# A change to a kernel

A Trainium2 kernel in raw Bass. Each change is traced through the code before it is run; then its result is given, and at the end why.

## The inputs

From the reference program:

~~~python
kernel_name = 'mk_early_fusion_embed_d1_tok_img256_r4_d7008b'
~~~

The reference program's inputs, by name, type and shape:

~~~text
x: float32 [4, 1, 224, 224]
x_txt: int32 [4, 32]
L0_tok_pe_w: float32 [64, 1, 4, 4]
L0_tok_pe_b: float32 [64]
L0_tok_pe_ng: float32 [64]
L0_tok_pe_nb: float32 [64]
L0_tok_n1g: float32 [2, 64]
L0_tok_n1b: float32 [2, 64]
L0_tok_qkv_w: float32 [2, 192, 64]
L0_tok_qkv_b: float32 [2, 192]
L0_tok_rpb: float32 [2, 169, 8]
L0_tok_proj_w: float32 [2, 64, 64]
L0_tok_proj_b: float32 [2, 64]
L0_tok_n2g: float32 [2, 64]
L0_tok_n2b: float32 [2, 64]
L0_tok_w1: float32 [2, 256, 64]
L0_tok_b1: float32 [2, 256]
L0_tok_w2: float32 [2, 64, 256]
L0_tok_b2: float32 [2, 64]
L0_txt_emb: float32 [64, 128]
L0_txt_ln_g: float32 [12, 128]
L0_txt_ln_b: float32 [12, 128]
L0_txt_W: float32 [12, 128, 256]
L0_txt_norm_g: float32 [128]
L0_txt_norm_b: float32 [128]
L0_attn_in_proj_w: float32 [256, 64]
L0_attn_in_proj_b: float32 [256]
L0_attn_conv_w: float32 [128, 4]
L0_attn_conv_b: float32 [128]
L0_attn_x_proj_w: float32 [48, 128]
L0_attn_dt_proj_w: float32 [128, 16]
L0_attn_dt_proj_b: float32 [128]
L0_attn_A_log: float32 [128, 16]
L0_attn_D_ssm: float32 [128]
L0_attn_out_proj_w: float32 [64, 128]
L0_attn_out_proj_b: float32 [64]
L0_attn_ln1_g: float32 [64]
L0_attn_ln1_b: float32 [64]
L0_attn_fc1_w: float32 [256, 64]
L0_attn_fc1_b: float32 [256]
L0_attn_fc2_w: float32 [64, 256]
L0_attn_fc2_b: float32 [64]
L0_attn_ln2_g: float32 [64]
L0_attn_ln2_b: float32 [64]
L0_ffn_Wg: float32 [64, 8]
L0_ffn_bg: float32 [8]
L0_ffn_W1: float32 [8, 64, 128]
L0_ffn_b1: float32 [8, 128]
L0_ffn_W2: float32 [8, 128, 64]
L0_ffn_b2: float32 [8, 64]
~~~

## The kernel

This version passes the check below. Parts that the changes do not touch are left out, as marked.

~~~python
import concourse.bass as bass
from concourse import mybir
from contextlib import ExitStack
FP32 = mybir.dt.float32
BF16 = mybir.dt.bfloat16
I32 = mybir.dt.int32
ALU = mybir.AluOpType
ACT = mybir.ActivationFunctionType
AX = mybir.AxisListType
P = 128
C = 64
SIDE = 56
IMG = SIDE * SIDE
TXT = 32
L = IMG + TXT
COLS = 2 * L
CH = 396
# ... lines 18 to 30 left out
NS = 16
DTR = 16
NCB = L // CH
# ... lines 34 to 40 left out
CREDIT = 32
# ... lines 42 to 64 left out
    def sb(self, ctx, name, shape, dt=FP32):
        return ctx.enter_context(self.nc.sbuf_tensor(name, shape, dt))
    def ps(self, ctx, name, shape, dt=FP32):
# ... lines 68 to 70 left out
    before = core.passes.get("loads", 0)
# ... lines 72 to 82 left out
def layer_norm(core, src, dst, gamma=None, beta=None, plus=None):
# ... lines 84 to 94 left out
    with ExitStack() as ctx:
# ... lines 96 to 105 left out
        with nc.Block() as block:
            @block.tensor
            def _(pe):
                def body(i):
                    for j in range(U):
                        c = i * U + j
                        pe.wait_ge(centred, CREDIT + B + c + 1 - U)
                        pe.matmul(mean[:, j, :CH], core.ones64[:, :], cols(src, i, j),
                                  start=True, stop=True).then_inc(mean_mm, 1)
                    for j in range(U):
                        c = i * U + j
                        pe.wait_ge(squared, CREDIT + B + c + 1)
                        pe.wait_ge(logged, CREDIT + B + c + 1 - U)
                        pe.matmul(var[:, j, :CH], core.ones64[:, :], sq[:, j, :],
                                  start=True, stop=True).then_inc(var_mm, 1)
                peeled(pe, NCH // U, body)
            @block.vector
            def _(dve):
                def body(i):
                    for j in range(U):
                        c = i * U + j
                        dve.wait_ge(mean_mm, CREDIT + B + c + 1)
                        dve.wait_ge(squared, CREDIT + B + c + 1 - U)
                        dve.wait_ge(scaled, CREDIT + B + c + 1 - U)
                        dve.tensor_tensor(xc[:, j, :], cols(src, i, j), mean[:, j, :CH],
                                          ALU.subtract).then_inc(centred, 1)
                    for j in range(U):
                        c = i * U + j
                        dve.wait_ge(rstd, CREDIT + B + c + 1)
                        dve.tensor_tensor(sc[:, j, :] if affine else cols(dst, i, j), xc[:, j, :],
                                          rs[:, j, :], ALU.mult).then_inc(scaled, 1)
                    for j in range(U if affine else 0):
                        c = i * U + j
                        dve.wait_ge(scaled, CREDIT + B + c + 1)
                        if plus is not None:
                            dve.wait_ge(added, CREDIT + added_before + c + 1 - U)
                        dve.tensor_scalar(out[:, j, :] if plus is not None else cols(dst, i, j),
                                          sc[:, j, :], gamma, beta, ALU.mult, ALU.add).then_inc(normed, 1)
# ... lines 144 to 147 left out
            def _(act):
                act.preload_act_table_set(LN_EXP)
                def body(i):
                    for j in range(U):
                        c = i * U + j
                        act.wait_ge(centred, CREDIT + B + c + 1)
                        act.wait_ge(var_mm, CREDIT + B + c + 1 - U)
                        act.activation(sq[:, j, :], xc[:, j, :], ACT.Square).then_inc(squared, 1)
                    for j in range(U):
                        c = i * U + j
                        act.wait_ge(var_mm, CREDIT + B + c + 1)
                        act.wait_ge(rstd, CREDIT + B + c + 1 - U)
                        act.activation(lg[:, j, :], var[:, j, :CH], ACT.Ln,
                                       bias=core.eps[:, :]).then_inc(logged, 1)
                    for j in range(U):
                        c = i * U + j
                        act.wait_ge(logged, CREDIT + B + c + 1)
                        act.wait_ge(scaled, CREDIT + B + c + 1 - U)
                        act.activation(rs[:, j, :], lg[:, j, :], ACT.Exp, scale=-0.5).then_inc(rstd, 1)
                peeled(act, NCH // U, body)
            if plus is not None:
                @block.gpsimd
                def _(pool):
                    def body(i):
                        for j in range(U):
                            c = i * U + j
                            pool.wait_ge(normed, CREDIT + B + c + 1)
                            pool.tensor_tensor(cols(plus, i, j), cols(plus, i, j), out[:, j, :],
                                               ALU.add).then_inc(added, 1)
                    peeled(pool, NCH // U, body)
def mlp(core, src, w1, b1, w2, b2, dst, residual, outer_gelu):
# ... lines 179 to 183 left out
    with ExitStack() as ctx:
# ... lines 185 to 190 left out
        with nc.Block() as block:
            @block.tensor
            def _(pe):
                def body(i):
                    for j in range(2):
                        c = i * 2 + j
                        def first(h):
                            pe.wait_ge(gelued, CREDIT + 4 * B + c * 4 + h + 1 - 4)
                            pe.matmul(up[:, h, :CH], w1[:, h, :], cols(src, i, j),
                                      start=True, stop=True).then_inc(up_mm, 1)
                        def second(h):
                            pe.wait_ge(gelued, CREDIT + 4 * B + c * 4 + h + 1)
                            if h == 0:
                                pe.wait_ge(closed if outer_gelu else written, CREDIT + (core.closed_before if outer_gelu else B) + c + 1 - 2)
                            m = pe.matmul(down[:, j, :CH], w2[:, h, :], hid[:, h, :],
                                          start=(h == 0), stop=(h == 3))
                            if h == 3:
                                m.then_inc(down_mm, 1)
                        for step, h in ((first, 0), (first, 1), (first, 2), (second, 0),
                                        (first, 3), (second, 1), (second, 2), (second, 3)):
                            step(h)
                peeled(pe, NCH // 2, body)
            @block.scalar
            def _(act):
                act.preload_act_table(ACT.Gelu)
                def body(i):
                    for j in range(2):
                        c = i * 2 + j
                        for h in range(4):
                            act.wait_ge(up_mm, CREDIT + 4 * B + c * 4 + h + 1)
                            act.wait_ge(down_mm, CREDIT + B + c)
                            act.activation(hid[:, h, :], up[:, h, :CH], ACT.Gelu,
                                           bias=b1[:, h:h + 1]).then_inc(gelued, 1)
                        if outer_gelu:
                            act.wait_ge(down_mm, CREDIT + B + c + 1)
                            act.wait_ge(written, CREDIT + B + c + 1 - 2)
                            act.activation(out[:, j, :], down[:, j, :CH], ACT.Gelu, bias=b2).then_inc(closed, 1)
                peeled(act, NCH // 2, body)
            @block.vector
            def _(dve):
                def body(i):
                    for j in range(2):
                        c = i * 2 + j
                        if outer_gelu:
                            dve.wait_ge(closed, CREDIT + core.closed_before + c + 1)
                            dve.tensor_tensor(cols(dst, i, j), cols(residual, i, j), out[:, j, :],
                                              ALU.add).then_inc(written, 1)
                        else:
                            dve.wait_ge(down_mm, CREDIT + B + c + 1)
                            dve.scalar_tensor_tensor(out=cols(dst, i, j), in0=down[:, j, :CH], scalar=b2,
                                                     in1=cols(residual, i, j), op0=ALU.add,
                                                     op1=ALU.add).then_inc(written, 1)
# ... lines 243 to 245 left out
def patch_embed(core, x, pe_w, pe_b, dst):
# ... lines 247 to 249 left out
    with ExitStack() as ctx:
        pix = core.sb(ctx, "pe_pix", [8, 2, SIDE, 4 * SIDE])
        acc = core.ps(ctx, "pe_acc", [P, 4, 512])
        with nc.Block() as block:
# ... lines 254 to 260 left out
            def _(pe):
                for b2 in range(2):
                    pe.wait_ge(pix_in, 16 * 4)
                    def body(i):
                        for j in range(4):
                            c = b2 * NW + i * 4 + j
                            pe.wait_ge(conv_out, CREDIT + c + 1 - 4)
                            for kw in range(4):
                                m = pe.matmul(acc[:, j, :ROW], pe_w[:, kw, :],
                                              pix[:, b2, bass.ds((i * 4 + j) * WS, WS), kw::4],
                                              start=(kw == 0), stop=(kw == 3))
                            m.then_inc(conv_mm, 1)
                    peeled(pe, NW // 4, body)
            @block.scalar
            def _(act):
                act.preload_act_table_set(LN_EXP)
                for b2 in range(2):
                    def body(i):
                        for j in range(4):
                            c = b2 * NW + i * 4 + j
                            act.wait_ge(conv_mm, CREDIT + c + 1)
                            act.activation(dst[:, bass.ds(b2 * L + (i * 4 + j) * ROW, ROW)], acc[:, j, :ROW],
                                           ACT.Identity, bias=pe_b).then_inc(conv_out, 1)
# ... lines 284 to 305 left out
def attention(core, xn, x, p, shifted):
# ... lines 307 to 318 left out
    with ExitStack() as ctx:
        def sb(name, shape, dt=FP32):
            return core.sb(ctx, f"at{blk}_{name}", shape, dt)
# ... lines 322 to 357 left out
        with nc.Block() as block:
            @block.gpsimd
            def _(pool):
                def stage(k, j, c):
                    pool.wait_ge(v_mm, CREDIT + BC + c + 1 - 2)
                    for part in window_parts(shifted, j, k):
                        last = pool.tensor_copy(window_view(xw[:, j, :], part), image_view(xn, j, part))
                    last.then_inc(staged, 1)
                def residual(k, j, c):
                    pool.wait_ge(proj_out, CREDIT + BC + c + 1)
                    for part in window_parts(shifted, j, k):
                        v = image_view(x, j, part)
                        last = pool.tensor_tensor(v, v, window_view(po[:, j, :], part), ALU.add)
                    last.then_inc(resid, 1)
                def normalise(g, buf):
                    pool.wait_ge(inverted, CREDIT + BQ + g + 1)
                    pr = e[:, buf].rearrange("p w (h m) -> p (w h) m", m=WN)
                    pool.tensor_tensor(pr, pr, rc[:, buf % 2, :].unsqueeze(2).to_broadcast([P, 2 * NH, WN]),
                                       ALU.mult).then_inc(probs, 1)
                def mask_heads(j, c, q):
# ... lines 378 to 381 left out
                    pool.tensor_tensor(km[:, j, 2 * q:2 * q + 2, :].rearrange("p w (h m) -> p w h m", m=WN),
# ... lines 383 to 385 left out
                                       ALU.mult).then_inc(k_masked, 1)
# ... lines 387 to 512 left out
            def _(act):
# ... lines 514 to 524 left out
                def exponential(c, q):
                    g = c * 4 + q
                    act.wait_ge(centred, CREDIT + BQ + g + 1)
                    act.activation(e[:, q], e[:, q], ACT.Exp).then_inc(exped, 1)
                def pt_copy(c, q, w):
# ... lines 530 to 532 left out
                    act.activation(pt[:, w, :], tp[0:2 * WN, :], ACT.Copy).then_inc(t_out, 1)
# ... lines 534 to 570 left out
            def _(dve):
                def q_copies(j, c):
                    dve.wait_ge(q_mm, CREDIT + BC + c + 1)
                    dve.wait_ge(s_mm, CREDIT + BQ + 4 * (c - 1))
                    for half in range(2):
                        rows = slice(64 * half, 64 * half + 64)
                        m = dve.tensor_scalar(qd[rows, j, :, 64 * half:64 * half + WN],
                                              gp[rows, :ROW].rearrange("p (w n) -> p w n", n=WN),
                                              p["bq"][rows, :], HD ** -0.5, ALU.add, ALU.mult)
                    m.then_inc(q_out, 1)
                def vt_copy(j, c, half_row):
                    dve.wait_ge(vt_mm, CREDIT + 2 * (BC + c) + half_row + 1)
                    dve.wait_ge(pv_mm, CREDIT + 8 * (BC + c - 1))
                    dve.tensor_tensor(vb[:, j, 4 * half_row:4 * half_row + 4, :, 0:2 * HD],
                                      gp[0:2 * WN, :].rearrange("p (w h d) -> p w h d", w=4, d=2 * HD),
                                      core.paritymask.rearrange("p (h d) -> p h d", d=2 * HD).unsqueeze(1)
                                      .to_broadcast([2 * WN, 4, NH, 2 * HD]), ALU.mult).then_inc(vt_out, 1)
                def add_bias(k, c, q):
                    g = c * 4 + q
                    sc = scores[:, q % 2, :, :NH * WN]
                    kind = (3 if isinstance(k, int) and k == NW - 1 else 0) + (1 if q == 3 else 0) if shifted else 0
# ... lines 592 to 633 left out
def text_tokens(core, tokens, txt_w, emb_vd, emb_dv, final_gb, logits):
# ... lines 635 to 640 left out
    with ExitStack() as ctx:
        def sb(name, shape, dt=FP32):
            return core.sb(ctx, f"tx_{name}", shape, dt)
# ... lines 644 to 649 left out
        with nc.Block() as block:
            @block.sync
            def _(sp):
                sp.dma_start(tok_i[:, :], tokens).then_inc(tok_in, 16)
                def body(i):
                    for j in range(2):
                        l = i * 2 + j
                        sp.wait_ge(step, CREDIT + (l - 2) * STEPS + GATES)
                        sp.dma_start(w[:, j, :], txt_w[bass.ds(l, 1)].rearrange("o p n -> p (o n)")).then_inc(weights[j], 16)
                peeled(sp, TL // 2, body)
            @block.tensor
            def _(pe):
# ... lines 662 to 667 left out
                def body(i):
                    for j in range(2):
                        l = i * 2 + j
                        base = l * STEPS
                        pe.wait_ge(step, CREDIT + base)
                        if isinstance(l, int) and l == 0:
                            pe.wait_ge(start, CREDIT + 4)
                        normal(base)
                        pe.wait_ge(weights[j], CREDIT + (i + 1) * 16)
                        pe.wait_ge(step, CREDIT + base + AFFINE)
                        pe.matmul(gates[:, 0:TT], w[:, j, 0:TD], h[:, :], start=True, stop=True)
                        pe.matmul(gates[:, TT:2 * TT], w[:, j, TD:2 * TD], h[:, :], start=True,
                                  stop=True).then_inc(step, 1)
                peeled(pe, TL // 2, body)
# ... lines 682 to 689 left out
            def _(act):
                act.preload_act_table_set(LN_EXP)
                def normal(base):
# ... lines 693 to 697 left out
                    act.activation(rs[:, :], lg[:, :], ACT.Exp, scale=-0.5).then_inc(step, 1)
                def body(l):
                    base = l * STEPS
                    normal(base)
                    act.wait_ge(step, CREDIT + base + GATES)
                    act.activation(ex[:, 0:2 * TT], gates[:, 0:2 * TT], ACT.Exp, scale=-1.0)
                    act.activation(ex[:, 2 * TT:3 * TT], gates[:, TT:2 * TT], ACT.Exp).then_inc(step, 1)
                peeled(act, TL, body)
                normal(TL * STEPS)
                act.wait_ge(final, CREDIT + 1)
                act.activation(logits, out[:, :2 * TXT].rearrange("p (b t) -> p b t", t=TXT), ACT.Copy).then_inc(final, 1)
            @block.vector
            def _(dve):
# ... lines 711 to 716 left out
                def normal(base, gamma, beta):
# ... lines 718 to 720 left out
                    dve.tensor_tensor(sc[:, :], xc[:, :], rs[:, :], ALU.mult).then_inc(step, 1)
                    dve.wait_ge(step, CREDIT + base + SCALE)
                    dve.tensor_scalar(h[:, :], sc[:, :], gamma, beta, ALU.mult, ALU.add).then_inc(step, 1)
                def body(i):
                    for j in range(2):
# ... lines 726 to 739 left out
                        dve.tensor_tensor(inp[:, :], cand[:, :], ex[:, TT:2 * TT], ALU.mult).then_inc(step, 1)
                        dve.wait_ge(step, CREDIT + base + INPUT)
                        dve.tensor_tensor_scan(hs[:, :], ex[:, 2 * TT:3 * TT], inp[:, :], 0.0, ALU.mult,
                                               ALU.add).then_inc(step, 1)
                        dve.wait_ge(step, CREDIT + base + SCAN)
                        dve.tensor_tensor(x[:, :], x[:, :], hs[:, :], ALU.add).then_inc(step, 1)
                peeled(dve, TL // 2, body)
                normal(TL * STEPS, final_gb[:, 0:1], final_gb[:, 1:2])
# ... lines 748 to 757 stand in the diff
        s("mb_bc"), s("mb_dtr"), s("mb_dtr_out"), s("mb_dt"), s("mb_dt_raw"), s("mb_dt_abs"), s("mb_dt_exp"),
        s("mb_dt_log"), s("mb_dt_done"), s("mb_u"))
    dt_plus1, dt_low, dt_high = s("mb_dt_plus1"), s("mb_dt_low"), s("mb_dt_high")
    dt_copied = s("mb_dt_copied")
    hi_out, rest_out, mid_out, split_out = s("mb_hi"), s("mb_rest"), s("mb_mid"), s("mb_split")
    cleared, b_mm, c_mm, decay, driven, scanned, c_out = (s("mb_cleared"), s("mb_b"), s("mb_c"), s("mb_decay"),
                                                          s("mb_driven"), s("mb_scanned"), s("mb_c_out"))
    read_dve, read_pool, y_mm = s("mb_read_dve"), s("mb_read_pool"), s("mb_y")
    skip, gated, out_mm, out_add = s("mb_skip"), s("mb_gated"), s("mb_out"), s("mb_out_add")
    with ExitStack() as ctx:
        def sb(name, shape, dt=FP32):
            return core.sb(ctx, f"mb_{name}", shape, dt)
        xi = sb("xi", [P, 3 + L])
# ... lines 771 to 777 stand in the diff
        hi, mid = sb("hi", [96, 1, CH], BF16), sb("mid", [96, 1, CH], BF16)
        rest = sb("rest", [96, 1, CH])
        da = sb("da", [P, 4, CH])
        raw, ab, ee, ll = (da[:, n:n + 1, :] for n in range(4))
# ... lines 782 to 788 stand in the diff
        dve_rank = {n: sum(1 for m in range(n) if m not in POOL_STATES) for n in range(NS)}
# ... lines 790 to 800 stand in the diff
            @block.tensor
            def _(pe):
                def project(b, i, c):
                    pe.wait_ge(in_out, CREDIT + c)
                    cols = xb[:, bass.ds(b * L + i * CH, CH)]
# ... lines 806 to 809 left out
                def select(b, i, c):
                    pe.wait_ge(activated, CREDIT + c + 1)
                    pe.wait_ge(rest_out, CREDIT + c)
                    pe.matmul(ps[2][0:96, :CH], p["w_bc"], at(u, i), start=True, stop=True).then_inc(bc_mm, 1)
                    pe.wait_ge(dtr_out, CREDIT)
                    pe.wait_ge(dtr_out, CREDIT + c)
                    pe.matmul(ps[3][0:DTR, :CH], p["w_dtr"], at(u, i), start=True, stop=True).then_inc(dtr_mm, 1)
# ... lines 817 to 851 stand in the diff
                    act.preload_act_table(ACT.Silu)
                def project(b, i, c):
                    act.wait_ge(in_mm, CREDIT + 2 * c + 1)
# ... lines 855 to 857 left out
                    act.activation(at(z, i), ps[1][:, :CH], ACT.Silu, bias=p["b_z"]).then_inc(gate_out, 1)
                    act.wait_ge(convolved, CREDIT + c + 1)
                    act.activation(at(u, i), cv[:, 2, :], ACT.Silu, bias=p["b_conv"]).then_inc(activated, 1)
                def exp_first(b):
                    act.preload_act_table_set(LN_EXP)
                def select(b, i, c):
                    act.wait_ge(bc_mm, CREDIT + c + 1)
                    act.wait_ge(split_out, CREDIT + c)
                    act.activation(hi[:, 0, :], ps[2][0:96, :CH], ACT.Copy).then_inc(hi_out, 1)
                    act.wait_ge(dtr_mm, CREDIT + c + 1)
                    act.wait_ge(dt_mm, CREDIT + c)
                    act.activation(dtr[:, 0, :], ps[3][0:DTR, :CH], ACT.Copy).then_inc(dtr_out, 1)
                    act.wait_ge(rest_out, CREDIT + c + 1)
                    act.activation(mid[:, 0, :], rest[:, 0, :], ACT.Copy).then_inc(mid_out, 1)
                    act.wait_ge(dt_raw, CREDIT + c + 1)
                    act.wait_ge(dt_done, CREDIT + c)
                    act.activation(ab[:, 0, :], raw[:, 0, :], ACT.Abs).then_inc(dt_abs, 1)
                    act.wait_ge(dt_abs, CREDIT + c + 1)
                    act.activation(ee[:, 0, :], ab[:, 0, :], ACT.Exp, scale=-1.0).then_inc(dt_exp, 1)
                    act.wait_ge(dt_plus1, CREDIT + c + 1)
                    act.activation(ll[:, 0, :], ab[:, 0, :], ACT.Ln).then_inc(dt_log, 1)
                def scan(b, i, c):
                    act.wait_ge(dt_done, CREDIT + (b + 1) * NCB)
# ... lines 881 to 896 stand in the diff
                    dve.wait_ge(convolved, CREDIT + b * NCB)
                    dve.memset(xi[:, 0:3], 0.0).then_inc(conv_step, 1)
                def project(b, i, c):
# ... lines 900 to 903 left out
                    dve.wait_ge(gated, CREDIT + b * NCB)
                    dve.wait_ge(activated, CREDIT + c)
                    dve.tensor_scalar(cv[:, 0, :], at(xi, i), p["taps"][:, 0:1], None, ALU.mult).then_inc(conv_step, 1)
                    for t in range(1, 4):
                        dve.wait_ge(conv_step, CREDIT + base + t)
                        dve.scalar_tensor_tensor(out=cv[:, 2 if t == 3 else t % 2, :],
                                                 in0=xi[:, bass.ds(i * CH + t, CH)], scalar=p["taps"][:, t:t + 1],
                                                 in1=cv[:, (t - 1) % 2, :], op0=ALU.mult, op1=ALU.add)\
                            .then_inc(convolved if t == 3 else conv_step, 1)
                def select(b, i, c):
                    dve.wait_ge(hi_out, CREDIT + c + 1)
                    dve.wait_ge(mid_out, CREDIT + c)
                    dve.scalar_tensor_tensor(out=rest[:, 0, :], in0=hi[:, 0, :], scalar=core.part[:, 0:1],
                                             in1=ps[2][0:96, :CH], op0=ALU.mult, op1=ALU.add).then_inc(rest_out, 1)
# ... lines 918 to 921 left out
                    dve.scalar_tensor_tensor(out=at(bc, i), in0=mid[:, 0, :], scalar=core.part[:, 1:2],
                                             in1=rest[:, 0, :], op0=ALU.mult, op1=ALU.add).then_inc(split_out, 1)
# ... lines 924 to 928 left out
                    dve.wait_ge(dt_log, CREDIT + c + 1)
                    dve.scalar_tensor_tensor(out=ll[:, 0, :], in0=raw[:, 0, :], scalar=0.0, in1=ll[:, 0, :],
                                             op0=ALU.max, op1=ALU.add).then_inc(dt_high, 1)
# ... lines 932 to 948 stand in the diff
                        if n in POOL_STATES:
                            dve.wait_ge(read_pool, CREDIT + c * NPOOL + pool_rank[n] + 1 - NPOOL)
                        dve.tensor_tensor_scan(hst[:, n, :], da[:, n % 4, :], dr[:, n % 2, :],
                                               hst[:, n, CH - 1:CH], ALU.mult, ALU.add).then_inc(scanned, 1)
                    def read(n):
                        if n in POOL_STATES:
                            return
# ... lines 956 to 962 stand in the diff
                            drive(n)
                        if n >= 1:
# ... lines 965 to 981 stand in the diff
                    for n in POOL_STATES:
                        r = pool_rank[n]
# ... lines 984 to 990 stand in the diff
    s = core.sem
    (score_mm, score_out, diff_mm, tied, beats, rank_mm, picked) = (
        s("me_score"), s("me_score_out"), s("me_diff"), s("me_tied"), s("me_beats"), s("me_rank"), s("me_picked"))
# ... lines 994 to 996 left out
    with ExitStack() as ctx:
        def sb(name, shape, dt=FP32):
            return core.sb(ctx, f"me_{name}", shape, dt)
# ... lines 1000 to 1002 left out
        ps = [core.ps(ctx, f"me_ps{n}", [P, 512]) for n in range(8)]
        def at(t, c):
            return t[:, bass.ds(c * CH, CH)]
        with nc.Block() as block:
            @block.tensor
            def _(pe):
                with pe.Fori(0, NCH) as c:
                    pe.wait_ge(picked, CREDIT + c)
                    pe.matmul(ps[0][0:2 * NE, :CH], p["wg"], at(xn, c), start=True, stop=True).then_inc(score_mm, 1)
# ... lines 1012 to 1019 left out
                    for n in range(NU + 2):
                        if n < NU:
                            half, ex = n % 2, n // 2
                            pe.wait_ge(gelued, CREDIT + c * NU + n + 1 - 2)
                            pe.matmul(ps[3 + n % 2][:, :CH], p["w1"][:, ex, half, :], at(xn, c), start=True,
# ... lines 1025 to 1035 left out
            def _(act):
                act.preload_act_table(ACT.Gelu)
                with act.Fori(0, NCH) as c:
# ... lines 1039 to 1047 left out
            def _(dve):
                with dve.Fori(0, NCH) as c:
                    dve.wait_ge(diff_mm, CREDIT + c + 1)
                    dve.wait_ge(each_mm, CREDIT + c * NU)
                    dve.tensor_scalar(tie[:, :], ps[1][:, :CH], 0.0, core.tie_wins[:, :], ALU.is_equal,
                                      ALU.mult).then_inc(tied, 1)
# ... lines 1054 to 1059 left out
                    for n in range(NU):
# ... lines 1061 to 1063 left out
                        dve.scalar_tensor_tensor(out=hm[:, n % 4, :], in0=ps[5 + n % 2][:, :CH], scalar=2.0,
                                                 in1=hid[:, n % 4, :], op0=ALU.is_lt,
                                                 op1=ALU.mult).then_inc(masked, 1)
                    dve.wait_ge(down_mm, CREDIT + (c + 1) * NU)
                    dve.tensor_tensor(at(x, c), at(x, c), ps[2][:, :CH], ALU.add).then_inc(added, 1)
def store(core, x, out):
# ... lines 1070 to 1074 left out
    with ExitStack() as ctx:
        st = core.sb(ctx, "st_in", [P, 2, CH])
        tok = core.sb(ctx, "st_tok", [T, 2, 4, P])
        ps = core.ps(ctx, "st_ps", [P, 2, 512])
        with nc.Block() as block:
            @block.scalar
            def _(act):
                with act.Fori(0, NCH // 2) as i:
                    for j in range(2):
                        c = i * 2 + j
                        act.wait_ge(turned, CREDIT + c + 1 - 2)
                        act.activation(st[:, j, :], x[:, bass.ds(c * CH, CH)], ACT.Copy).then_inc(copied, 1)
            @block.tensor
            def _(pe):
                with pe.Fori(0, NCH // 2) as i:
                    for j in range(2):
# ... lines 1091 to 1093 left out
                        for t in range(4):
                            m = pe.transpose(ps[0:T, j, t * P:(t + 1) * P], st[:, j, t * T:(t + 1) * T],
                                             core.ident[:, :])
                        m.then_inc(turned, 1)
            @block.vector
            def _(dve):
                with dve.Fori(0, NCH // 2) as i:
# ... lines 1101 to 1106 left out
            def _(sp):
                for b2 in range(2):
                    with sp.Fori(0, NCB // 2) as i:
                        for j in range(2):
                            c = b2 * NCB + i * 2 + j
# ... lines 1112 to 1117 left out
def build(nc, tiles, ins, out):
    with ExitStack() as life:
        core = Core(nc, life)
        core.closed_before = 0
        def group(ctx, name):
# ... lines 1123 to 1126 left out
            for n, (first, rows, shape) in table.items():
# ... lines 1128 to 1130 left out
                v = whole[0:rows, first:first + size]
                if len(shape) == 2:
                    v = v.rearrange("p (a b) -> p a b", a=shape[0])
                elif len(shape) == 3:
# ... lines 1135 to 1143 left out
        core.ones64, core.ones128, core.ident = g["ones64"], g["ones128"], g["ident"]
        core.headmask, core.iota = g["headmask"], g["iota"]
        core.paritymask = g["paritymask"]
        core.eps = eps_t
# ... lines 1148 to 1180 left out
        with nc.Block() as block:
            @block.vector
            def _(dve):
                dve.tensor_copy(x[:, :].rearrange("p (b l) -> p b l", l=L)[:, :, IMG:L], txt[:, :, :]).then_inc(made, 1)
        layer_norm(core, x, y)
        with ExitStack() as ctx:
            whole, p = group(ctx, "mamba")
            load(core, [(whole[:, :], ins["mamba"])])
            with ExitStack() as inner:
                xb = core.sb(inner, "xb", [C, 4 * L])
                a_t = core.sb(inner, "a_t", [P, NS])
                core.select = core.sb(inner, "select", [96, 2 * NS, P], BF16)
# ... lines 1193 to 1195 left out
                with nc.Block() as block:
# ... lines 1197 to 1203 left out
                    def _(act):
                        act.activation(a_t[:, :], p["A_log"], ACT.Exp).then_inc(core.sem("a_exp"), 1)
                    @block.vector
                    def _(dve):
# ... lines 1208 to 1210 left out
                        dve.tensor_scalar(a_t[:, :], a_t[:, :], -1.0, None, ALU.mult).then_inc(made, 1)
# ... lines 1212 to 1240 left out
def _pack(np, arrays):
    width = sum(int(np.prod(a.shape[1:])) for a in arrays.values())
    packed, table, first = np.zeros((P, width), np.float32), {}, 0
# ... lines 1244 to 1378 left out
~~~

## The check

Each version is built for the chip and then run in the instruction-level simulator with its race detector on. The run must end, and the outputs must be finite and agree with the reference within bounds. A version can fail by a data race, a semaphore race, a deadlock, NaN or inf, wrong values, a read of memory that it has not written, or a refusal by the build. The simulator fills memory that was never written with NaN and refuses most reads of bytes that still belong to an earlier tile.

## Change 1, to the kernel above

~~~diff
--- before.py
+++ after.py
@@ -748,10 +748,14 @@
 def mamba(core, xb, p, spare):
     nc = core.nc
     s = core.sem
-    POOL_STATES = tuple(n for n in range(NS) if n % 5 in (1, 3))
+    POOL_STATES = tuple(n for n in range(NS) if n % 4)
     NPOOL = len(POOL_STATES)
     NDVE = NS - NPOOL
-    HCB = 4
+    HCB = 8
+    CSB = 4 if NPOOL % 4 == 0 else 3 if NPOOL % 3 == 0 else 2
+    YLAG = 4
+    OUT_AT = 8
+    CBANK = (2, 3, 6, 7)
     (in_mm, in_out, convolved, activated, gate_out) = (s("mb_in"), s("mb_in_out"), s("mb_conv"), s("mb_act"), s("mb_gate"))
     conv_step = s("mb_conv_step")
     (bc_mm, dtr_mm, dtr_out, dt_mm, dt_raw, dt_abs, dt_exp, dt_log, dt_done, u_done) = (
@@ -771,7 +775,7 @@
         u = spare[:, 0:L]
         z = spare[:, L:2 * L]
         dt = xi[:, 3:3 + L]
-        du = sb("du", [P, L])
+        du = sb("du", [P, CH])
         bc = sb("bc", [96, L], BF16)
         cv = sb("cv", [P, 3, CH])
         dtr = sb("dtr", [DTR, 1, CH])
@@ -782,7 +786,7 @@
         dr = sb("dr", [P, 2, CH])
         dtc = sb("dtc", [P, CH])
         hst = sb("hst", [P, NS, CH])
-        cs = sb("cs", [P, 2, CH])
+        cs = sb("cs", [P, CSB, CH])
         hc = sb("hc", [P, HCB, CH])
         yt, yg = cv[:, 0, :], cv[:, 1, :]
         ps = [core.ps(ctx, f"mb_ps{n}", [P, 512]) for n in range(8)]
@@ -790,11 +794,17 @@
         pool_rank = {n: sum(1 for m in range(n) if m in POOL_STATES) for n in range(NS)}
         def per_batch(eng, phases):
             with eng.Fori(0, 4) as b:
-                for first, body in phases:
+                for first, body, last in phases:
                     if first is not None:
                         first(b)
-                    with eng.Fori(0, NCB) as i:
-                        body(b, i, b * NCB + i)
+                    if last is None:
+                        with eng.Fori(0, NCB) as i:
+                            body(b, i, b * NCB + i)
+                    else:
+                        body(b, 0, b * NCB)
+                        with eng.Fori(1, NCB) as i:
+                            body(b, i, b * NCB + i)
+                        last(b)
         def at(t, i):
             return t[:, bass.ds(i * CH, CH)]
         with nc.Block() as block:
@@ -817,35 +827,46 @@
                     pe.wait_ge(dtr_out, CREDIT + c + 1)
                     pe.wait_ge(dt_raw, CREDIT + c)
                     pe.matmul(ps[4][:, :CH], p["w_dt"], dtr[:, 0, :], start=True, stop=True).then_inc(dt_mm, 1)
-                def scan(b, i, c):
-                    def y_sum(n):
-                        if n in POOL_STATES:
-                            pe.wait_ge(read_pool, CREDIT + c * NPOOL + pool_rank[n] + 1)
-                        else:
-                            pe.wait_ge(read_dve, CREDIT + c * NDVE + dve_rank[n] + 1)
-                        if n == 0:
-                            pe.wait_ge(skip, CREDIT + c)
-                        pe.matmul(ps[4][:, :CH], core.ident[:, :], hc[:, n % HCB, :], start=(n == 0),
-                                  stop=(n == NS - 1)).then_inc(y_mm, 1)
-                    pe.wait_ge(split_out, CREDIT + (b + 1) * NCB)
-                    for n in range(NS + 3):
-                        if n < NS:
-                            pe.wait_ge(driven, CREDIT + c * NS + n + 1 - 2)
-                            pe.matmul(ps[n % 2][:, :CH], core.select[:, n, :], at(bc, i), start=True,
-                                      stop=True).then_inc(b_mm, 1)
-                            m = (n - 2) % NS
-                            if m in POOL_STATES:
-                                pe.wait_ge(c_out, CREDIT + (c - (n < 2)) * NPOOL + pool_rank[m] + 1)
-                            else:
-                                pe.wait_ge(read_dve, CREDIT + (c - (n < 2)) * NDVE + dve_rank[m] + 1)
-                            pe.matmul(ps[2 + n % 2][:, :CH], core.select[:, NS + n, :], at(bc, i), start=True,
-                                      stop=True).then_inc(c_mm, 1)
-                        if n >= 3:
-                            y_sum(n - 3)
+                def y_sum(c, n):
+                    if n in POOL_STATES:
+                        pe.wait_ge(read_pool, CREDIT + c * NPOOL + pool_rank[n] + 1)
+                    else:
+                        pe.wait_ge(read_dve, CREDIT + c * NDVE + dve_rank[n] + 1)
+                    if n == 0:
+                        pe.wait_ge(skip, CREDIT + c)
+                    pe.matmul(ps[4][:, :CH], core.ident[:, :], hc[:, n % HCB, :], start=(n == 0),
+                              stop=(n == NS - 1)).then_inc(y_mm, 1)
+                def project_out(c):
                     pe.wait_ge(gated, CREDIT + c + 1)
                     pe.wait_ge(out_add, CREDIT + c)
                     pe.matmul(ps[5][0:C, :CH], p["w_out"], yg, start=True, stop=True).then_inc(out_mm, 1)
-                per_batch(pe, [(None, project), (None, select), (None, scan)])
+                def scan(b, i, c):
+                    first = isinstance(i, int)
+                    if first:
+                        pe.wait_ge(split_out, CREDIT + (b + 1) * NCB)
+                    for n in range(NS):
+                        pe.wait_ge(driven, CREDIT + c * NS + n + 1 - 2)
+                        pe.matmul(ps[n % 2][:, :CH], core.select[:, n, :], at(bc, i), start=True,
+                                  stop=True).then_inc(b_mm, 1)
+                        m = (n - 4) % NS
+                        if m in POOL_STATES:
+                            pe.wait_ge(c_out, CREDIT + (c - (n < 4)) * NPOOL + pool_rank[m] + 1)
+                        else:
+                            pe.wait_ge(read_dve, CREDIT + (c - (n < 4)) * NDVE + dve_rank[m] + 1)
+                        pe.matmul(ps[CBANK[n % 4]][:, :CH], core.select[:, NS + n, :], at(bc, i), start=True,
+                                  stop=True).then_inc(c_mm, 1)
+                        if n >= YLAG:
+                            y_sum(c, n - YLAG)
+                        elif not first:
+                            y_sum(c - 1, NS + n - YLAG)
+                        if n == OUT_AT and not first:
+                            project_out(c - 1)
+                def scan_last(b):
+                    c = b * NCB + NCB - 1
+                    for n in range(NS - YLAG, NS):
+                        y_sum(c, n)
+                    project_out(c)
+                per_batch(pe, [(None, project, None), (None, select, None), (None, scan, scan_last)])
             @block.scalar
             def _(act):
                 def silu_first(b):
@@ -881,16 +902,18 @@
                     act.wait_ge(decay, CREDIT + c * NS)
                     act.activation(dtc[:, :], at(dt, i), ACT.Copy).then_inc(dt_copied, 1)
                     act.wait_ge(dt_copied, CREDIT + c + 1)
-                    for n in range(NS):
-                        act.wait_ge(scanned, CREDIT + c * NS + n + 1 - 4)
-                        act.activation(da[:, n % 4, :], dtc[:, :], ACT.Exp, scale=p["A"][:, n:n + 1]).then_inc(decay, 1)
+                    for n in range(NS + 1):
+                        if n < NS:
+                            act.wait_ge(scanned, CREDIT + c * NS + n + 1 - 4)
+                            act.activation(da[:, n % 4, :], dtc[:, :], ACT.Exp, scale=p["A"][:, n:n + 1])\
+                                .then_inc(decay, 1)
                         m = n - 1
                         if m in POOL_STATES:
                             r = pool_rank[m]
                             act.wait_ge(c_mm, CREDIT + c * NS + m + 1)
-                            act.wait_ge(read_pool, CREDIT + c * NPOOL + r + 1 - 2)
-                            act.activation(cs[:, r % 2, :], ps[2 + m % 2][:, :CH], ACT.Copy).then_inc(c_out, 1)
-                per_batch(act, [(silu_first, project), (exp_first, select), (None, scan)])
+                            act.wait_ge(read_pool, CREDIT + c * NPOOL + r + 1 - CSB)
+                            act.activation(cs[:, r % CSB, :], ps[CBANK[m % 4]][:, :CH], ACT.Copy).then_inc(c_out, 1)
+                per_batch(act, [(silu_first, project, None), (exp_first, select, None), (None, scan, None)])
             @block.vector
             def _(dve):
                 def conv_first(b):
@@ -932,17 +955,18 @@
                     dve.wait_ge(dt_low, CREDIT + c + 1)
                     dve.wait_ge(dt_high, CREDIT + c + 1)
                     dve.tensor_tensor(at(dt, i), ll[:, 0, :], ee[:, 0, :], ALU.subtract).then_inc(dt_done, 1)
-                    dve.wait_ge(dt_done, CREDIT + c + 1)
-                    dve.tensor_tensor(at(du, i), at(dt, i), at(u, i), ALU.mult).then_inc(u_done, 1)
                 def scan_first(b):
                     dve.wait_ge(read_pool, CREDIT + b * (NCB * NPOOL))
                     dve.memset(hst[:, :, CH - 1], 0.0).then_inc(cleared, 1)
                 def scan(b, i, c):
-                    dve.wait_ge(u_done, CREDIT + (b + 1) * NCB)
+                    dve.wait_ge(dt_done, CREDIT + (b + 1) * NCB)
+                    dve.wait_ge(driven, CREDIT + c * NS)
+                    dve.tensor_tensor(du[:, :], at(dt, i), at(u, i), ALU.mult).then_inc(u_done, 1)
+                    dve.wait_ge(u_done, CREDIT + c + 1)
                     dve.wait_ge(cleared, CREDIT + b + 1)
                     def drive(n):
                         dve.wait_ge(b_mm, CREDIT + c * NS + n + 1)
-                        dve.tensor_tensor(dr[:, n % 2, :], at(du, i), ps[n % 2][:, :CH], ALU.mult).then_inc(driven, 1)
+                        dve.tensor_tensor(dr[:, n % 2, :], du[:, :], ps[n % 2][:, :CH], ALU.mult).then_inc(driven, 1)
                     def step(n):
                         dve.wait_ge(driven, CREDIT + c * NS + n + 1)
                         dve.wait_ge(decay, CREDIT + c * NS + n + 1)
@@ -956,7 +980,7 @@
                         dve.wait_ge(scanned, CREDIT + c * NS + n + 1)
                         dve.wait_ge(c_mm, CREDIT + c * NS + n + 1)
                         dve.wait_ge(y_mm, CREDIT + c * NS + n + 1 - HCB)
-                        dve.tensor_tensor(hc[:, n % HCB, :], hst[:, n, :], ps[2 + n % 2][:, :CH],
+                        dve.tensor_tensor(hc[:, n % HCB, :], hst[:, n, :], ps[CBANK[n % 4]][:, :CH],
                                           ALU.mult).then_inc(read_dve, 1)
                     for n in range(NS + 1):
                         if n < NS:
@@ -965,17 +989,32 @@
                             read(n - 1)
                         if n < NS:
                             step(n)
+                        if not isinstance(i, int):
+                            if n == YLAG - 1:
+                                skip_term(i - 1, c - 1)
+                            if n == YLAG:
+                                gate(i - 1, c - 1)
+                            if n == OUT_AT + 1:
+                                add_out(b, i - 1, c - 1)
+                def skip_term(i, c):
                     dve.wait_ge(y_mm, CREDIT + (c + 1) * NS)
                     dve.scalar_tensor_tensor(out=yt, in0=at(u, i), scalar=p["D"], in1=ps[4][:, :CH],
                                              op0=ALU.mult, op1=ALU.add).then_inc(skip, 1)
+                def gate(i, c):
                     dve.wait_ge(skip, CREDIT + c + 1)
                     dve.wait_ge(out_mm, CREDIT + c)
                     dve.tensor_tensor(yg, yt, at(z, i), ALU.mult).then_inc(gated, 1)
+                def add_out(b, i, c):
                     dve.wait_ge(out_mm, CREDIT + c + 1)
                     cols = xb[:, bass.ds(b * L + i * CH, CH)]
                     dve.scalar_tensor_tensor(out=cols, in0=ps[5][0:C, :CH], scalar=p["b_out"], in1=cols,
                                              op0=ALU.add, op1=ALU.add).then_inc(out_add, 1)
-                per_batch(dve, [(conv_first, project), (None, select), (scan_first, scan)])
+                def scan_last(b):
+                    c = b * NCB + NCB - 1
+                    skip_term(NCB - 1, c)
+                    gate(NCB - 1, c)
+                    add_out(b, NCB - 1, c)
+                per_batch(dve, [(conv_first, project, None), (None, select, None), (scan_first, scan, scan_last)])
             @block.gpsimd
             def _(pool):
                 with pool.Fori(0, 4 * NCB) as c:
@@ -984,7 +1023,7 @@
                         pool.wait_ge(scanned, CREDIT + c * NS + n + 1)
                         pool.wait_ge(c_out, CREDIT + c * NPOOL + r + 1)
                         pool.wait_ge(y_mm, CREDIT + c * NS + n + 1 - HCB)
-                        pool.tensor_tensor(hc[:, n % HCB, :], hst[:, n, :], cs[:, r % 2, :],
+                        pool.tensor_tensor(hc[:, n % HCB, :], hst[:, n, :], cs[:, r % CSB, :],
                                            ALU.mult).then_inc(read_pool, 1)
 def experts(core, xn, x, p):
     nc = core.nc
~~~

### Trace

**Step 1. Hunks in order.**
- Constants: `POOL_STATES` becomes n % 4 ≠ 0, so NPOOL = 12 and NDVE = 4 (states 0, 4, 8, 12). HCB = 8, CSB = 4, YLAG = 4, OUT_AT = 8, `CBANK = (2, 3, 6, 7)`.
- `du` shrinks from [P, L] to [P, CH]; `cs` goes to 4 slots, `hc` to 8.
- `per_batch`: a phase with a `last` peels trip 0 and runs `Fori(1, NCB)`, then `last(b)`.
- PE scan: C matmuls use four banks; y sums lag four states and cross trips; `project_out(c-1)` moves to n = 8; `scan_last` drains.
- ACT scan: loop to NS + 1, so m = 15 is copied; `cs` and bank indices change.
- DVE select loses the `dt_done` self-wait and the `du` product; scan gains them per chunk.
- DVE read takes its bank from `CBANK`; skip, gate and add move into the next trip.
- Pool: `cs` index r % CSB.

**Step 2. Space and names.** L = 8·396 = 3168. Per partition `du` drops 11088 bytes, `hc` gains 6336 and `cs` gains 3168, so the total shrinks. PSUM still has the same eight tensors. `skip_term`, `gate` and `add_out` are defined after `scan` but before `per_batch` runs, so the names resolve. The peeled call gives an int `i`, and `isinstance(i, int)` separates the trips. Expressions such as `(l - 2) * STEPS` in the text code show that `i - 1` and `c - 1` are of an accepted form.

**Step 3. C banks.** Matmul n writes `CBANK[n % 4]`; the previous user is m = (n − 4) % 16, in the same bank.
- n = 0: m = 12, a DVE state, wait `read_dve` ≥ CREDIT + (c−1)·4 + 3 + 1.
- n = 1: m = 13, rank 9, wait `c_out` ≥ CREDIT + (c−1)·12 + 10, the count of copy 13.
- n = 8: m = 4, wait `read_dve` ≥ CREDIT + 4c + 2.

At c = 0 these are at most CREDIT. ACT reads `CBANK[m % 4]` after `c_mm` ≥ 16c + m + 1, and DVE likewise. Does select collide through banks 2 and 3? Select's bank 2 is read for `hi` and `rest`, both behind `split_out` ≥ (b+1)·8, which the first trip waits for. Bank 3's reader is `dtr_out`, waited in PE select. On the return to select, `scan_last` has waited for every C reader through `read_dve` and `read_pool`. Banks 6 and 7 have no other printed use in mamba; the matmuls of `project` stand in left-out lines 806 to 809.

**Step 4. cs slots.** Copy r writes slot r % 4 after `read_pool` ≥ 12c + r − 3, which says reader r − 4 is done. Since 12 is a multiple of 4, r = 0 of trip c meets r = 8 of trip c − 1, with wait 12c − 3 = 12(c−1) + 9, reader 8 counted. Without the NS + 1 loop state 15 would never be copied; with it ACT's n = 16 gives `c_out` twelve increments per trip.

**Step 5. hc slots.** State n writes slot n % 8 after `y_mm` ≥ 16c + n − 7, so sum n − 8 has read it. DVE owns slots 0 and 4, Pool the rest. At n = 0 of trip c the threshold is 16c − 7, sum 8 of c − 1, which PE issued at n = 12 of the previous trip. At n = 4 it is 16c − 3, sum 12, issued at n = 0 of this trip, before DVE needs it.

**Step 6. The y accumulation in bank 4.** PE order in a middle trip: sums 12 to 15 of c − 1 at n = 0..3, then sums 0 to 11 of c. Counts run in order, so `y_mm` ≥ 16c means c − 1 is complete. Sum 0 with `start=True` waits `skip` ≥ c, so `skip_term(c-1)` has read bank 4. PE's `project_out` falls between sums 4 and 5 but writes bank 5, another zero region. In trip 0 of a batch sums 12 to 15 are skipped because the previous `scan_last` did them. Against the dt matmul in bank 4: its last DVE read precedes the DVE work behind `read_dve`, which sum 0 awaits.

**Step 7. Can the shifted tail deadlock?** DVE at n = 3 waits `y_mm` ≥ 16c. PE reaches sum 15 at its n = 3, needing drive(1) of c, `c_out` 15 and `read_pool` 15 of c − 1. ACT makes that copy at n = 16 of trip c − 1, behind only `c_mm` 15 and Pool reader 7. Pool then needs `y_mm` ≥ 16(c−1) + 8, given at PE n = 11 of c − 1. DVE's own drive(3) needs `b_mm` 4, issued before sum 15. PE n = 4 awaits `skip`, given right then. PE n = 8 needs drive(6), read(4), which falls at DVE n = 5, and `gated` ≥ c from DVE n = 4. DVE n = 9 needs `b_mm` for 9, after `project_out`, whose needs were met at DVE n = 5 and n = 6. `add_out` there awaits `out_mm` ≥ c, already issued. In `scan_last` both sides use the same order, skip, gate, out, add. No cycle.

**Step 8. yt, yg, bank 5, xb.** `gate(c-1)` waits `skip` ≥ c and `out_mm` ≥ c − 1, so yg's old reader is finished. `project_out(c-1)` waits `gated` ≥ c and `out_add` ≥ c − 1, freeing bank 5. `skip_term(c)` rewrites yt only after `add_out(c-1)` awaited `out_mm` ≥ c, which follows the gate. The conv of the next batch uses cv[0] and cv[1] after `scan_last` has awaited `out_mm`. The columns (i − 1)·CH match c − 1.

**Step 9. du.** Trip c writes `du` after `driven` ≥ 16c, all earlier drives done; drives follow `u_done` ≥ c + 1, and one increment per trip now gives exactly that. `dt_done` ≥ (b+1)·8 covers the RAW on dt that the removed wait covered. Does that removed wait protect scratch in select? The subtraction reads `ll` and `ee`; ACT rewrites `ab` only after `dt_done` ≥ c, and `ee` and `ll` follow that. `raw` was last read by the `dt_high` op, awaited earlier. Lines 924 to 928 are left out, but their operands depend on that ACT chain for `ab` and `ee`.

**Step 10. Next batch overwriting dt, u, z.** The new late reads are dt and u in the `du` product, u in skip and z in gate. PE's next project follows `project_out`, which awaited `gated` of the last chunk, so ACT's write of z behind `in_mm` is ordered. u is rewritten behind `convolved`, later on DVE. dt is read before those, so xi is safe too. Banks 0 and 1: sum 15 awaited `read_pool`, hence `scanned` 15, hence the drives.

**Step 11. dr and hst with fewer DVE reads.** drive(n) reuses dr[n % 2] of step(n−2). Pool states no longer make DVE wait on `scanned`, but step(n−1) awaited `driven` n − 1, whose drive stood behind step(n−2) on the strict FIFO that the Trainium skill's PSUM page states for VectorE. The Trainium skill's VectorE page warns that same-engine read-after-write needs a semaphore; hst's carry is covered, since step on a Pool state awaits `read_pool` of the previous trip, which needed `scanned`, and DVE states had read(n) await `scanned`. The memset awaits `read_pool` ≥ 96b.

**Step 12. Weighing.** Every moved read has a matching count. The riskiest access is the sum of c with `start=True` into bank 4 while the previous skip is pending, closed by `pe.wait_ge(skip, CREDIT + c)`. Residual risk lies in register pressure from more wait expressions and in unseen lines. The forecast is a pass.

Verdict before the run: it passes the check (chance of passing: 87 in 100).

### Result

The version passed the check.

## Why change 1 passed

A near version deadlocked:

~~~text
DeadlockException: Deadlock detected!
simulate(): machine quiescent with 9 timeline(s) still parked — deadlock:
  Core 0: PE waits for PL, PL waits for ACT, ACT waits for PE.
  The program has branches, so an instruction said to be still to come may never run.
  Core 0: PE is stuck at I-9448 (Matmult, kernel.py:828): mb_read_pool (Sem181) is 43 and must be >= 44. PL I-10082 (TensorTensor, kernel.py:987) adds 1 on each pass of its loop, and PL is stuck in that loop at I-10173; 11 more instructions would add to it.
[cut]
~~~

From that version to this one (the hunks that bear on the fault; 9 others are left out):

~~~diff
--- before.py
+++ after.py
@@ -882,14 +903,16 @@
                     act.activation(dtc[:, :], at(dt, i), ACT.Copy).then_inc(dt_copied, 1)
                     act.wait_ge(dt_copied, CREDIT + c + 1)
-                    for n in range(NS):
-                        act.wait_ge(scanned, CREDIT + c * NS + n + 1 - 4)
-                        act.activation(da[:, n % 4, :], dtc[:, :], ACT.Exp, scale=p["A"][:, n:n + 1]).then_inc(decay, 1)
+                    for n in range(NS + 1):
+                        if n < NS:
+                            act.wait_ge(scanned, CREDIT + c * NS + n + 1 - 4)
+                            act.activation(da[:, n % 4, :], dtc[:, :], ACT.Exp, scale=p["A"][:, n:n + 1])\
+                                .then_inc(decay, 1)
                         m = n - 1
                         if m in POOL_STATES:
                             r = pool_rank[m]
                             act.wait_ge(c_mm, CREDIT + c * NS + m + 1)
-                            act.wait_ge(read_pool, CREDIT + c * NPOOL + r + 1 - 2)
-                            act.activation(cs[:, r % 2, :], ps[2 + m % 2][:, :CH], ACT.Copy).then_inc(c_out, 1)
-                per_batch(act, [(silu_first, project), (exp_first, select), (None, scan)])
+                            act.wait_ge(read_pool, CREDIT + c * NPOOL + r + 1 - CSB)
+                            act.activation(cs[:, r % CSB, :], ps[CBANK[m % 4]][:, :CH], ACT.Copy).then_inc(c_out, 1)
+                per_batch(act, [(silu_first, project, None), (exp_first, select, None), (None, scan, None)])
             @block.vector
             def _(dve):
~~~

The easiest place to break is the last state. `POOL_STATES` now holds every n with `n % 4` nonzero, so NPOOL = 12 and state 15 belongs to Pool. ACT copies state `m = n - 1`, so a loop over `range(NS)` ends at m = 14 and never copies state 15.

The near version kept that loop. Its message fits: `mb_read_pool` is 43 and must be >= 44. With CREDIT = 32, 44 is `CREDIT + c * NPOOL + pool_rank[15] + 1` at c = 0, that is 32 + 11 + 1. Eleven Pool states were done. PE waits for Pool's twelfth; Pool waits for ACT's twelfth `c_out`; ACT waits for PE. The message names the engines but not ACT's semaphore; `c_mm` of the next trip is likely.

Here `for n in range(NS + 1)`, with the exponential under `if n < NS`, lets n = 16 copy m = 15. `c_out` then rises twelve times a trip, as Pool's and PE's waits count. The rule, that each trip's increments must reach what the waits count unless a starting credit, a prologue, an earlier trip, the next trip or a tail such as `scan_last` makes up the rest, comes from the code and the message. The original kernel was safe because its Pool states were 1, 3, 6, 8, 11 and 13: 15 was a DVE state.

The reordered tail also needs the sums, `skip`, `gated` and `out_mm` in matching order on PE and DVE; the pass bears that out in the simulator only.

On a chip. No chip run of this version is shown, and a pass in the simulator leaves that open.

The trace in hindsight. Step 4 decided it: "Without the NS + 1 loop state 15 would never be copied" is the near version's deadlock. Step 7 then traced the shifted tail.

Step 3 is false in "At c = 0 these are at most CREDIT": its listed n = 8 wait is CREDIT + 2 at c = 0; only the waits with n < 4 fit the words. Step 7 is false in "behind only c_mm 15 and Pool reader 7": ACT's copy of state 15 also stands behind its exponential for state 15, which waits for `scanned` of state 11.

Steps 3 and 9 leaned on left-out lines (`project`'s matmuls, the `dt_plus1` and `dt_low` lines). The pass settles those doubts and register pressure for this check.

To carry over. When a change reassigns states between engines, check that a loop trailing by one (`m = n - 1`) still reaches the last state, by comparing increments per trip with the count the waits use.
